# A change to a kernel

A Trainium2 kernel in raw Bass. Each change is traced through the code before it is run; then its result is given, and at the end why.

## The inputs

From the reference program:

~~~python
kernel_name = 'mk_flamingo_gated_d4_seqx_r4_a2a067'
~~~

The reference program's inputs, by name, type and shape:

~~~text
x: float32 [16, 128, 256]
ctx_1024: float32 [16, 128, 256]
fside_Bx1xSxS2_0: float32 [16, 1, 128, 128]
mask_BxSxS2_bk0: bool [16, 128, 128]
mask_BxS2_bk0: bool [16, 128]
g_xattn: float32 [4]
g_ffn: float32 [4]
L0_xattn_Wq: float32 [256, 256]
L0_xattn_bq: float32 [256]
L0_xattn_Wk: float32 [256, 256]
L0_xattn_bk: float32 [256]
L0_xattn_Wv: float32 [256, 256]
L0_xattn_bv: float32 [256]
L0_xattn_Wo: float32 [256, 256]
L0_xattn_bo: float32 [256]
L0_ffn_router_w: float32 [8, 256]
L0_ffn_gate_w: float32 [8, 704, 256]
L0_ffn_up_w: float32 [8, 704, 256]
L0_ffn_down_w: float32 [8, 256, 704]
L1_xattn_Wq: float32 [256, 256]
L1_xattn_bq: float32 [256]
L1_xattn_Wk: float32 [256, 256]
L1_xattn_bk: float32 [256]
L1_xattn_Wv: float32 [256, 256]
L1_xattn_bv: float32 [256]
L1_xattn_Wout: float32 [256, 256]
L1_xattn_bout: float32 [256]
L1_ffn_gate_w: float32 [8, 256]
L1_ffn_gate_bias: float32 [8]
L1_ffn_w1: float32 [8, 512, 256]
L1_ffn_w2: float32 [8, 256, 512]
L1_ffn_w3: float32 [8, 512, 256]
L1_ffn_sw1: float32 [512, 256]
L1_ffn_sw2: float32 [256, 512]
L1_ffn_sw3: float32 [512, 256]
L2_xattn_Wq: float32 [256, 256]
L2_xattn_bq: float32 [256]
L2_xattn_Wk: float32 [256, 256]
L2_xattn_bk: float32 [256]
L2_xattn_Wv: float32 [256, 256]
L2_xattn_bv: float32 [256]
L2_xattn_Wo: float32 [256, 256]
L2_xattn_bo: float32 [256]
L2_ffn_phi_w: float32 [2048, 256]
L2_ffn_phi_b: float32 [2048]
L2_ffn_expert_w: float32 [64, 256, 256]
L2_ffn_expert_b: float32 [64, 256]
L3_xattn_W_Q: float32 [256, 1024]
L3_xattn_W_K: float32 [256, 1024]
L3_xattn_W_V: float32 [256, 1024]
L3_xattn_W_O: float32 [1024, 256]
L3_ffn_Wq: float32 [256, 512]
L3_ffn_bq: float32 [512]
L3_ffn_bn_gamma: float32 [64]
L3_ffn_bn_beta: float32 [64]
L3_ffn_sub_key0: float32 [32, 32]
L3_ffn_sub_key1: float32 [32, 32]
L3_ffn_expert_down: float32 [256, 256]
L3_ffn_expert_up: float32 [256, 256]
~~~

## The kernel

This version passes the check below. Parts that the changes do not touch are left out, as marked.

~~~python
import numpy as np
import concourse.bass as bass
from concourse import mybir
F32, BF16, I32, U8 = mybir.dt.float32, mybir.dt.bfloat16, mybir.dt.int32, mybir.dt.uint8
ALU, ACT, AX = mybir.AluOpType, mybir.ActivationFunctionType, mybir.AxisListType
BYTES = {F32: 4, BF16: 2, I32: 4, U8: 1}
P = 128
B, S, D = 16, 128, 256
T = B * S
KD = D // P
HEADS = 16
EPS = 1e-5
# ... lines 13 to 16 left out
SLOTS = 2048
NEXP, PSLOT = 64, 32
ST = SLOTS // P
QPARTS, KPARTS = (0, 0, 1, 1, 0, 2, 1, 2), (0, 1, 0, 1, 2, 0, 2, 1)
TERMS = len(QPARTS)
QH, QD, NKEY, TOPK = 8, 64, 32, 4
# ... lines 23 to 25 left out
    def up(self):
        self.value += self.unit
        return self.semaphore, self.unit
    def at(self, n):
        return self.semaphore, self.start + n * self.unit
    def now(self):
        return self.semaphore, self.value
class Core:
# ... lines 34 to 36 left out
        self.floor, self.limit, self.at = nc.sbuf_base // 32 * 32 + 32, SBUF_END, 0
        self.ahead = {}
        self.banks = [nc.alloc_psum_tensor(f"bank{i}", [P, 512], F32).ap() for i in range(8)]
        self.freed = [None] * 8
        self.turns, self.turn_bank = 0, {}
        self.x = self.sb("x_residual", [P, B, D])
        self.xn = self.sb("x_normed", [P, B, D])
        self.xnT = self.sb("x_normed_T", [P, KD, T])
# ... lines 45 to 47 left out
        self.before = self.sb("strictly_before", [P, P])
        self.neg_ident = self.sb("minus_identity", [P, P], BF16)
        self.identb = self.sb("identity_bf16", [P, P], BF16)
        self.onesb = self.sb("ones_bf16", [P, P], BF16)
# ... lines 52 to 59 left out
        self.vstep = self.named("vector_step")
# ... lines 61 to 71 left out
        self.xnT_ready = self.named("x_normed_T")
# ... lines 73 to 92 left out
        ap, self.at = self.place(name, shape, dtype, self.at)
        assert self.at <= self.limit, (name, self.at, self.limit)
        return ap
    def dram(self, name, shape, dtype):
        return self.nc.dram_tensor(name, shape, dtype, kind="Internal").ap()
    def take(self, *banks):
        for event in {self.freed[i] for i in banks if self.freed[i]}:
            self.nc.tensor.wait_ge(*event)
        for i in banks:
            self.freed[i] = None
# ... lines 103 to 107 left out
    def transpose(self, out, in_):
        return self.nc.tensor.transpose(out, in_, self.ident)
# ... lines 110 to 132 left out
        self.freed[i] = self.xnT_ready.at(s * B + b + 1)
    def ln_keep(self, s, b):
        a = self.nc.scalar
        bank = self.banks[self.turn_bank["ln", s, b]]
        a.wait_ge(*self.xn_turned.at(s * B + b + 1))
        a.activation(self.xnT[:, :, b * P:(b + 1) * P], bank[:, 0:KD * P].rearrange("p (k t) -> p k t", k=KD),
                     ACT.Copy).then_inc(*self.xnT_ready.up())
# ... lines 140 to 211 left out
class Attention:
    def __init__(self, c, layer, dk, group, scale, mask, tail, ahead):
        self.c, self.layer, self.dk, self.group, self.scale, self.mask = c, layer, dk, group, scale, mask
# ... lines 215 to 222 left out
        c.at = c.floor
# ... lines 224 to 257 left out
        sig = c.named
# ... lines 259 to 270 left out
        self.o_projected = sig("attention_projected")
# ... lines 272 to 285 left out
    def order_projections(self):
        groups, units = B // self.group, 2 * B
        self.first = self.projections(0)
        early = [x for x in self.projections(1) if x[1] != "q"] if self.small else []
        self.early = early
# ... lines 291 to 314 left out
    def pe_project(self, x):
        c, t, (g, kind, m) = self.c, self.c.nc.tensor, x
        tok, i = self.tok, self.c.turn((self.layer, x))
        bank = c.banks[i]
        if kind == "v":
            bi, half = m
# ... lines 321 to 370 left out
        c.freed[0] = c.freed[1] = self.maxed.at(u + 1)
# ... lines 372 to 392 left out
        c.freed[2] = c.freed[3] = self.exped.at(u + 1)
# ... lines 394 to 445 left out
        c.freed[i] = c.ln_var.at((self.s + 1) * B + b + 1)
# ... lines 447 to 477 left out
    def act_project(self, x):
        c, a, (g, kind, m) = self.c, self.c.nc.scalar, x
        bank = c.banks[c.turn_bank[self.layer, x]]
        tok, dst = self.tok, g % 2
        if kind == "v":
            if self.bias:
                return
            bi, half = m
# ... lines 486 to 556 left out
    def dve_project(self, x):
        c, v, (g, kind, m) = self.c, self.c.nc.vector, x
        bank = c.banks[c.turn_bank[self.layer, x]]
# ... lines 560 to 575 left out
        y, part = self.raw[n % 2], self.parts[n // 2 % 2]
# ... lines 577 to 776 left out
class SmallAttention:
    def __init__(self, c, layer, mask, tail, ahead, limit):
        self.c, self.layer, self.mask, self.tail, self.ahead = c, layer, mask, tail, ahead
        self.s, self.group, self.scale = 2 * layer, 4, 0.25
        self.tok = 4 * P
        c.at, c.limit = c.floor, limit
# ... lines 783 to 802 left out
        sig = c.named
# ... lines 804 to 810 left out
        self.o_projected = sig("attention_projected")
# ... lines 812 to 824 left out
        self.first = self.projections(0)
        self.early = [x for x in self.projections(1) if x[1] != "q"]
# ... lines 827 to 841 left out
        bank = c.banks[i]
        c.freed[i] = self.keeper(x)
# ... lines 844 to 880 left out
        c.freed[0] = c.freed[1] = self.maxed.at(u + 1)
# ... lines 882 to 900 left out
        c.freed[2] = c.freed[3] = self.exped.at(u + 1)
# ... lines 902 to 912 left out
        for part in range(2):
# ... lines 914 to 930 left out
        c.freed[i] = c.ln_var.at((self.s + 1) * B + b + 1)
# ... lines 932 to 963 left out
        bank = c.banks[c.turn_bank[self.layer, x]]
# ... lines 965 to 1009 left out
        bank = c.banks[c.turn_bank[self.layer, x]]
# ... lines 1011 to 1028 left out
    def dve_normalize(self, b):
        c, v = self.c, self.c.nc.vector
        bank = c.banks[4 + b % 2]
# ... lines 1032 to 1034 left out
        sums = bank[:, KD * P:2 * KD * P]
        if self.mask:
            v.tensor_scalar(self.recips, sums, 1e-30, None, ALU.max).then_inc(*c.vstep.up())
            v.wait_ge(*c.vstep.now())
            sums = self.recips
# ... lines 1040 to 1154 left out
class Moe:
# ... lines 1156 to 1189 left out
        c, topk, blocks, sig = self.c, self.topk, self.blocks, self.c.named
        self.front = front
        c.at = c.floor
# ... lines 1193 to 1195 left out
        self.back = [c.high("gathered", [P, D]) for _ in range(self.nb)]
# ... lines 1197 to 1241 left out
        c.freed[o] = self.cols_kept.at(i + 1)
# ... lines 1243 to 1278 left out
        c.freed[o] = self.y_kept.at(s + 1)
    def pe(self):
# ... lines 1281 to 1283 left out
        t.wait_ge(*c.xnT_ready.at((self.s + 1) * B))
# ... lines 1285 to 1294 left out
        c.freed[0] = c.freed[1] = self.pos_set.at(self.topk)
# ... lines 1296 to 1305 left out
    def act(self):
        c, a = self.c, self.c.nc.scalar
        if self.shared:
            a.wait_ge(*self.prob_made.at(1))
            a.activation(self.prob, self.logits, ACT.Exp).then_inc(*self.prob_made.up())
# ... lines 1311 to 1324 left out
    def act_cols(self, i):
# ... lines 1326 to 1329 left out
        a.activation(self.cols[i % 2], c.banks[c.turn_bank[self.layer, "block", i]][:, 0:KD * P].rearrange("p (k t) -> p k t", k=KD),
                     ACT.Copy).then_inc(*self.cols_kept.up())
    def dve_first_max(self, values, pick):
        c, v = self.c, self.c.nc.vector
        spread = lambda m: m[:, :, None].to_broadcast([P, B, 8])
        v.tensor_reduce(self.top, values, AX.X, ALU.max).then_inc(*c.vstep.up())
        v.wait_ge(*c.vstep.now())
        v.tensor_tensor(self.equal, values, spread(self.top), ALU.is_equal).then_inc(*c.vstep.up())
# ... lines 1338 to 1340 left out
        v.tensor_reduce(self.top, self.equal, AX.X, ALU.max).then_inc(*c.vstep.up())
        v.wait_ge(*c.vstep.now())
        v.tensor_tensor(pick, self.equal, spread(self.top), ALU.is_equal).then_inc(*c.vstep.up())
        v.wait_ge(*c.vstep.now())
    def dve_softmax(self):
        c, v = self.c, self.c.nc.vector
        spread = lambda m: m[:, :, None].to_broadcast([P, B, 8])
        v.tensor_reduce(self.top, self.logits, AX.X, ALU.max).then_inc(*c.vstep.up())
        v.wait_ge(*c.vstep.now())
        v.tensor_tensor(self.logits, self.logits, spread(self.top), ALU.subtract).then_inc(*self.prob_made.up())
        v.wait_ge(*self.prob_made.at(2))
        v.tensor_reduce(self.top, self.prob, AX.X, ALU.add).then_inc(*c.vstep.up())
        v.wait_ge(*c.vstep.now())
        v.reciprocal(self.top, self.top).then_inc(*c.vstep.up())
        v.wait_ge(*c.vstep.now())
        v.tensor_tensor(self.prob, self.prob, spread(self.top), ALU.mult).then_inc(*c.vstep.up())
        v.wait_ge(*c.vstep.now())
        v.tensor_tensor(self.logits, self.prob, self.bias8[:, None, :].to_broadcast([P, B, 8]), ALU.add).then_inc(*c.vstep.up())
        v.wait_ge(*c.vstep.now())
    def dve_choose(self, n):
        c, v = self.c, self.c.nc.vector
        self.dve_first_max(self.logits, self.picks[n])
        if n + 1 < self.topk:
            v.tensor_scalar(self.tmp8, self.picks[n], BIG, None, ALU.mult).then_inc(*c.vstep.up())
            v.wait_ge(*c.vstep.now())
            v.tensor_tensor(self.logits, self.logits, self.tmp8, ALU.subtract).then_inc(*c.vstep.up())
            v.wait_ge(*c.vstep.now())
        if self.shared:
            v.tensor_tensor(self.tmp8, self.prob, self.picks[n], ALU.mult).then_inc(*c.vstep.up())
            v.wait_ge(*c.vstep.now())
            v.tensor_reduce(self.tw[n], self.tmp8, AX.X, ALU.add).then_inc(*c.vstep.up())
# ... lines 1372 to 1374 left out
    def dve_places(self):
# ... lines 1376 to 1383 left out
        v.tensor_tensor(self.more, self.upto[:, :, B - 1:B].to_broadcast([P, 8, B]), self.step, ALU.is_gt).then_inc(*c.vstep.up())
        v.wait_ge(*c.vstep.now())
        v.tensor_reduce(self.nblk, self.more, AX.X, ALU.add).then_inc(*c.vstep.up())
        v.wait_ge(*c.vstep.now())
        v.tensor_tensor(self.upto, self.upto, self.total, ALU.subtract).then_inc(*c.vstep.up())
        v.tensor_tensor_scan(self.end, self.ones8, self.nblk, 0.0, ALU.mult, ALU.add).then_inc(*c.vstep.up())
        v.wait_ge(*c.vstep.now())
        v.tensor_tensor(self.base, self.end, self.nblk, ALU.subtract).then_inc(*c.vstep.up())
        v.tensor_tensor(self.past, self.index, self.end[:, None, :].to_broadcast([P, blocks, 8]), ALU.is_ge).then_inc(*c.vstep.up())
        v.wait_ge(*c.vstep.now())
        v.tensor_scalar(self.base, self.base, float(P), None, ALU.mult).then_inc(*c.vstep.up())
        v.tensor_reduce(self.eid, self.past, AX.X, ALU.add).then_inc(*c.vstep.up())
# ... lines 1396 to 1401 left out
        v.tensor_tensor(self.rank, self.rank, self.base[:, None, :].to_broadcast([P, B, 8]), ALU.add).then_inc(*c.vstep.up())
        v.wait_ge(*c.vstep.now())
        for n in range(self.topk):
            v.tensor_tensor(self.tmp8, self.rank, self.picks[n], ALU.mult).then_inc(*c.vstep.up())
            v.wait_ge(*c.vstep.now())
            v.tensor_reduce(self.pos[n], self.tmp8, AX.X, ALU.add).then_inc(*c.vstep.up())
# ... lines 1408 to 1425 left out
        bank = c.banks[4 + s % 2][:, 0:D]
# ... lines 1427 to 1454 left out
    def pool(self):
        c, g, n = self.c, self.c.nc.gpsimd, self.blocks
        g.wait_ge(*self.front.o_projected.at(B))
# ... lines 1458 to 1476 left out
    def pool_gather(self, m):
# ... lines 1478 to 1481 left out
        g.indirect_dma_start(self.back[m % self.nb], None, self.ys,
# ... lines 1483 to 1490 left out
    def sp_load_weights(self, i):
# ... lines 1492 to 1497 left out
        q.dma_start(self.weights[i % self.nw], self.c.d[f"L{self.layer}_experts"][bass.ds(row, P), :]).then_inc(
            *self.w_loaded[i % self.nw].up())
    def sp(self):
        c, q, blocks = self.c, self.c.nc.sync, self.blocks
        q.wait_ge(*self.tables_set.at(4))
        half = blocks * P // (2 * P)
        q.dma_start(self.xs[0:half * 2 * P, :].rearrange("(p n r) d -> p n (r d)", p=P, r=2),
                    self.zeros[:, None, :].to_broadcast([P, half, 2 * D])).then_inc(*self.zeroed.up())
        if blocks % 2:
            q.dma_start(self.xs[half * 2 * P:, :], self.zeros[:, 0:D]).then_inc(*self.zeroed.up())
# ... lines 1508 to 1526 left out
    def tail_dve(self, k):
        c, v = self.c, self.c.nc.vector
        if k < B:
            for n in range(self.topk):
# ... lines 1531 to 1536 left out
                v.scalar_tensor_tensor(c.x[:, k, :], self.back[m % self.nb], scale, c.x[:, k, :],
# ... lines 1538 to 1550 left out
    def tail_act(self, k):
        if 2 <= k < B + 2:
            self.c.ln_keep(self.s + 1, k - 2)
class BiasParts:
    def __init__(self, c):
        self.c = c
        c.limit = SBUF_END
        self.y, self.part = c.high("slot_bias", [ST, P]), c.high("slot_bias_parts", [ST, 3, P], BF16)
        self.dram = c.dram("phi_b_parts", [3, SLOTS], BF16)
        self.loaded, self.split, self.stored = (c.named("slot_bias_loaded", 16), c.named("slot_bias_split"),
                                                c.named("slot_bias_stored", 16))
    def dve(self):
        v, c = self.c.nc.vector, self.c
        v.wait_ge(*self.loaded.at(1))
        for n in range(3):
            v.tensor_copy(self.part[:, n, :], self.y).then_inc(*(self.split if n == 2 else c.vstep).up())
            if n < 2:
                v.wait_ge(*c.vstep.now())
                v.tensor_tensor(self.y, self.y, self.part[:, n, :], ALU.subtract).then_inc(*c.vstep.up())
                v.wait_ge(*c.vstep.now())
    def sp(self):
# ... lines 1572 to 1574 left out
        q.dma_start(self.dram.rearrange("n (s p) -> s n p", p=P), self.part).then_inc(*self.stored.up())
        q.wait_ge(*self.stored.at(1))
class Soft:
    s = 5
    def __init__(self, c):
        self.c = c
        c.limit = SBUF_END
        self.phi, self.phi_at = c.high("phiT", [P, KD, SLOTS]), c.limit
        self.phib = c.high("phi_b_parts", [3, SLOTS], BF16)
        self.low = c.limit
        self.phi_loaded = c.named("phi_loaded", 16)
    def ahead_dve(self):
        pass
    def ahead_sp(self):
        q = self.c.nc.sync
        q.dma_start(self.phib, self.c.bias_parts.dram).then_inc(*self.phi_loaded.up())
# ... lines 1591 to 1630 stand in the diff
        self.stats_made, self.slot_rstd = sig("slot_stats"), sig("slot_rstd")
# ... lines 1632 to 1656 stand in the diff
        c, t = self.c, self.c.nc.tensor
        tiles = range(gp * self.group, (gp + 1) * self.group)
        n = gp * (ST // 2) + j // 2
        o = 4 + n % 2
        c.take(o)
        t.wait_ge(*self.disp_made.at(tiles[-1] + 1))
        for i in range(2):
            for b in tiles:
                mm = t.matmul(c.banks[o][:, i * D:(i + 1) * D], self.disp[b % self.nd][:, (j + i) * P:(j + i + 1) * P],
                              c.xn[:, b, :], start=b == tiles[0], stop=b == tiles[-1])
        mm.then_inc(*self.sums_made.up())
        c.freed[o] = self.sums_kept.at(n + 1)
    def pe_turn_slots(self, s):
# ... lines 1670 to 1675 left out
        c.freed[i] = self.xtT_kept.at(s + 1)
    def pe_expert(self, s):
        c, t = self.c, self.c.nc.tensor
        o = s % 2
        c.take(o)
        t.wait_ge(*self.ew_loaded[s % self.ne].at(s // self.ne + 1))
        t.wait_ge(*self.xtT_kept.at(s + 1))
        for j in range(4):
            for k in range(KD):
                mm = t.matmul(c.banks[o][j * PSLOT:(j + 1) * PSLOT, 0:D], self.xtT[:, k, s * P + j * PSLOT:s * P + (j + 1) * PSLOT],
                              self.ew[s % self.ne][:, j, k, :], start=k == 0, stop=k == KD - 1)
        mm.then_inc(*self.expert_made.up())
        c.freed[o] = self.yt_made.at(s + 1)
# ... lines 1689 to 1705 stand in the diff
                self.pe_turn_slots(2 * n - 3)
# ... lines 1707 to 1752 stand in the diff
                    a.wait_ge(*self.normed.at(s + 1))
                    if s >= 4:
                        a.wait_ge(*self.slot_turned.at(s - 3))
                    a.activation(self.xt[s % 4], self.acc[:, s, :], ACT.Tanh).then_inc(*self.tanhed.up())
            if n >= 2:
                for s in (2 * n - 4, 2 * n - 3):
                    bank = c.banks[c.turn_bank["slots", s]]
# ... lines 1760 to 1799 stand in the diff
        target, src = self.acc[:, j:j + 2, :], c.banks[4 + n % 2].rearrange("p (s d) -> p s d", d=D)
        v.wait_ge(*self.sums_made.at(n + 1))
        if gp == 0:
            v.tensor_copy(target, src).then_inc(*self.sums_kept.up())
        else:
            v.wait_ge(*self.sums_kept.at(n + 1 - ST // 2))
            v.tensor_tensor(target, target, src, ALU.add).then_inc(*self.sums_kept.up())
# ... lines 1807 to 1816 left out
    def dve_slot_norm(self, j):
        v = self.c.nc.vector
        v.wait_ge(*self.slot_rstd.at(j // 2 + 1))
        for s in (j, j + 1):
            v.tensor_scalar(self.acc[:, s, :], self.acc[:, s, :], self.smv[:, s, 0:1], self.srs[:, s:s + 1],
                            ALU.subtract, ALU.mult).then_inc(*self.normed.up())
# ... lines 1823 to 1839 stand in the diff
            if n >= 4:
                for s in (2 * n - 8, 2 * n - 7):
                    if s == 0:
# ... lines 1843 to 1849 stand in the diff
                v.wait_ge(*self.combined.at(b + 1))
                c.update(b, c.banks[4 + b % 2][:, 0:D], 6)
                v.wait_ge(*c.vstep.now())
                c.ln_stats(b)
    def pool(self):
        c, g = self.c, self.c.nc.gpsimd
# ... lines 1856 to 1873 stand in the diff
            g.tensor_scalar(self.sve[:, j:j + 2, None], self.smv[:, j:j + 2, 1:2], EPS, None, ALU.add).then_inc(*c.gstep.up())
            g.wait_ge(*c.gstep.now())
            g.tensor_tensor(self.srs[:, j:j + 2], self.sve[:, j:j + 2], c.half_power[:, 0:2], ALU.pow).then_inc(*self.slot_rstd.up())
        for b in range(B):
            c.ln_power(self.s + 1, b)
    def sp_load_expert(self, s):
        q = self.c.nc.sync
        if s >= self.ne:
            q.wait_ge(*self.expert_made.at(s - self.ne + 1))
        q.dma_start(self.ew[s % self.ne], self.c.d["expert_w"][s]).then_inc(*self.ew_loaded[s % self.ne].up())
# ... lines 1884 to 1906 stand in the diff
    def all_taken(self, engine):
        pass
    def tail_pe(self, k):
        pass
    def tail_act(self, k):
# ... lines 1912 to 1916 left out
class Peer:
    s = 7
    QT, NG = QH * QD // P, 2 * QH
    def __init__(self, c):
        self.c = c
        c.limit, c.at = SBUF_END, c.floor
        t = c.tmp
        self.wq, self.down, self.up = t("wq", [P, KD, QH * QD]), t("downT", [P, KD, D]), t("up", [P, 2, D])
# ... lines 1925 to 1931 left out
    def ahead_sp(self):
        q, d = self.c.nc.sync, self.c.d
        q.wait_ge(*self.front.projected.at(len(self.front.place_of)))
# ... lines 1935 to 1945 left out
        c, sig, QT, NG = self.c, self.c.named, self.QT, self.NG
        c.at = self.weights_end
# ... lines 1948 to 1986 left out
    def misc(self, key):
        c = self.c
        i = c.turn_bank["peer", key] = 4 + self.misc_n % 2
        self.misc_n += 1
        c.take(i)
        return c.banks[i]
    def misc_bank(self, key):
        return self.c.banks[self.c.turn_bank["peer", key]]
    def pe_gelu(self, n):
        c, t, (g, m) = self.c, self.c.nc.tensor, self.gelus[n]
        c.take(n % 4)
        for k in range(KD):
            mm = t.matmul(c.banks[n % 4], self.down[:, k, m * P:(m + 1) * P], c.xnT[:, k, g * 512:(g + 1) * 512],
                          start=k == 0, stop=k == KD - 1)
        mm.then_inc(*self.gelu_made.up())
        c.freed[n % 4] = self.gelu_kept.at(n + 1)
    def pe_scores(self, b):
        c, t = self.c, self.c.nc.tensor
        sbank, nbank = b % 2, 2 + b % 2
        c.take(sbank)
# ... lines 2007 to 2010 left out
        c.freed[sbank] = self.s_kept.at(b + 1)
        c.take(nbank)
# ... lines 2013 to 2016 left out
        c.freed[nbank] = self.n_kept.at(b + 1)
    def pe_experts(self, b):
        t = self.c.nc.tensor
        bank = self.misc(("experts", b))
# ... lines 2021 to 2029 left out
        bank = self.misc(("out", b))
# ... lines 2031 to 2035 left out
    def pe(self):
# ... lines 2037 to 2039 left out
        for g in range(4):
            t.wait_ge(*c.xnT_ready.at(self.s * B + 4 * g + 4))
# ... lines 2042 to 2049 left out
        bank = self.misc("keys")
# ... lines 2051 to 2055 left out
        bank = self.misc("moments")
# ... lines 2057 to 2084 left out
    def act(self):
        c, a, QT = self.c, self.c.nc.scalar, self.QT
        a.wait_ge(*self.front.o_projected.at(B))
# ... lines 2088 to 2095 left out
        a.activation(self.kT, self.misc_bank("keys")[:, 0:P], ACT.Copy).then_inc(*self.kT_kept.up())
# ... lines 2097 to 2101 left out
        for b in range(B):
# ... lines 2103 to 2105 left out
            a.activation(self.ex, self.ex, ACT.Exp).then_inc(*self.ex_made.up())
    def dve_tables(self):
        c, v = self.c, self.c.nc.vector
        v.wait_ge(*self.front.o_projected.at(B))
# ... lines 2110 to 2112 left out
        v.tensor_reduce(self.kn, self.keysq, AX.X, ALU.add).then_inc(*c.vstep.up())
# ... lines 2114 to 2120 left out
        v.tensor_reduce(self.blocks32, c.ident.rearrange("p (i c) -> p i c", c=32), AX.X, ALU.add).then_inc(*self.tables_set.up())
# ... lines 2122 to 2127 left out
    def dve_query_stats(self):
# ... lines 2129 to 2145 left out
        v.tensor_tensor(self.var, self.mom[:, 1:2], self.var, ALU.subtract).then_inc(*c.vstep.up())
# ... lines 2147 to 2153 left out
        v.tensor_tensor(self.sh, self.beta, self.sh, ALU.subtract).then_inc(*self.shift_made.up())
# ... lines 2155 to 2158 left out
    def dve_choice(self, b):
        c, v, NG = self.c, self.c.nc.vector, self.NG
        spread = lambda m: m[:, :, None].to_broadcast([P, NG, NKEY])
# ... lines 2162 to 2169 left out
        v.tensor_tensor(s, c.banks[b % 2].rearrange("p (g k) -> p g k", k=NKEY), spread(self.inv[b % 2]), ALU.mult).then_inc(*self.s_kept.up())
# ... lines 2171 to 2177 left out
        v.tensor_tensor(self.g4, self.v8[:, :, 0:TOPK], kth.to_broadcast([P, NG, TOPK]), ALU.is_gt).then_inc(*c.vstep.up())
# ... lines 2179 to 2181 left out
        v.tensor_reduce(self.need, self.g4, AX.X, ALU.add).then_inc(*c.vstep.up())
# ... lines 2183 to 2189 left out
        v.tensor_tensor(self.cnt, self.cnt, spread(self.need), ALU.is_le).then_inc(*c.vstep.up())
# ... lines 2191 to 2198 left out
        v.tensor_reduce(self.zsum, s, AX.X, ALU.add).then_inc(*c.vstep.up())
        v.wait_ge(*c.vstep.now())
        v.reciprocal(self.zsum, self.zsum).then_inc(*self.z_made.up())
# ... lines 2202 to 2215 left out
    def dve_rest(self, b):
# ... lines 2217 to 2221 left out
        v.tensor_reduce(self.restw[b % 2], halves[:, 0, :, D // NKEY:], AX.XY, ALU.add).then_inc(*self.rest_made.up())
# ... lines 2223 to 2235 left out
    def pool_norms(self, b):
        c, g = self.c, self.c.nc.gpsimd
        g.wait_ge(*self.n_kept.at(b + 1))
        g.tensor_tensor(self.inv[b % 2], self.inv[b % 2], c.half_power[:, 0:1].to_broadcast([P, self.NG]), ALU.pow).then_inc(*self.inv_made.up())
    def pool(self):
        c, g, NG, rows = self.c, self.c.nc.gpsimd, self.NG, D // NKEY
        spread = lambda m: m[:, :, None].to_broadcast([P, NG, NKEY])
        g.wait_ge(*self.front.o_projected.at(B))
# ... lines 2244 to 2252 left out
        for b in range(B):
# ... lines 2254 to 2257 left out
            g.tensor_tensor(self.ex, s, self.v8[:, :, 0:1].to_broadcast([P, NG, NKEY]), ALU.subtract).then_inc(*self.less_made.up())
# ... lines 2259 to 2261 left out
            g.tensor_tensor(s, s, spread(self.zsum), ALU.mult).then_inc(*self.w_made.up())
            halves = s.rearrange("p (h c) k -> p c h k", c=2)
            first = halves[:, 0, :, 0:rows][:, :, :, None].to_broadcast([P, QH, rows, NKEY])
# ... lines 2265 to 2285 left out
def program(nc, d, out):
# ... lines 2287 to 2291 left out
    front = SmallAttention(c, 0, False, begin, moe0, c.limit)
# ... lines 2293 to 2296 left out
    front = SmallAttention(c, 1, True, moe0, moe1, moe0.attention_limit)
# ... lines 2298 to 2301 left out
    front = SmallAttention(c, 2, False, moe1, soft, moe1.attention_limit)
# ... lines 2303 to 2310 left out
    front = Attention(c, 3, 64, 2, 0.125, "keys", soft, peer)
    peer.front = front
# ... lines 2313 to 2338 left out
        n, inter, _ = gate.shape
# ... lines 2340 to 2373 left out
~~~

## The check

Each version is built for the chip and then run in the instruction-level simulator with its race detector on. The run must end, and the outputs must be finite and agree with the reference within bounds. A version can fail by a data race, a semaphore race, a deadlock, NaN or inf, wrong values, a read of memory that it has not written, or a refusal by the build. The simulator fills memory that was never written with NaN and refuses most reads of bytes that still belong to an earlier tile.

## Change 1, to the kernel above

~~~diff
--- before.py
+++ after.py
@@ -1591,40 +1591,41 @@
         q.dma_start(self.phi, self.c.d["phiT"]).then_inc(*self.phi_loaded.up())
     def begin(self, front):
         c, sig, self.front = self.c, self.c.named, front
-        self.group, self.nd, self.ne = 4, 6, 3
+        self.group, self.nd, self.ne, self.nl, self.nc = 4, 8, 7, 3, 3
         c.at, c.limit = c.floor, self.low
         t = c.tmp
         self.acc = t("slot_sums", [P, ST, D])
         disp_at = c.at
         self.disp = [t("dispatch", [P, SLOTS]) for _ in range(self.nd)]
         lg_at = c.at
-        self.lg = [t("slot_logits", [P, SLOTS]) for _ in range(2)]
-        comb_at = c.at
-        self.comb = [t("combine", [P, SLOTS]) for _ in range(3)]
-        self.combT = t("combineT", [P, ST, P])
-        self.gmax, self.gsum = t("expert_max", [P, NEXP]), t("expert_sum", [P, NEXP])
+        self.lg = [t("slot_logits", [P, SLOTS]) for _ in range(self.nl)]
+        early = [t("expert_w", [P, 4, KD, D])]
+        self.gmax, self.gsum = t("expert_max", [P, NEXP], BF16), t("expert_sum", [P, NEXP])
         self.smax, self.ssum = t("slot_max", [P, PSLOT]), t("slot_sum", [P, PSLOT])
         self.xt = [t("slots_normed", [P, D]) for _ in range(4)]
         self.sst, self.smv = t("slot_stats", [P, ST, 6]), t("slot_mean_var", [P, ST, 2])
         self.sve, self.srs = t("slot_var_eps", [P, ST]), t("slot_rstd", [P, ST])
-        self.ct_dram = c.dram("combineT_rows", [B, P, ST * P], F32)
+        self.comb_dram = c.dram("combine_exp_rows", [B, P, SLOTS], F32)
         c.limit = SBUF_END
         c.at = self.phi_at
         self.xtT = t("slots_normed_T", [P, KD, SLOTS])
-        c.at = lg_at
+        c.at = lg_at + 4 * SLOTS
         self.yt = t("slot_outputs", [P, ST, D])
-        c.at = comb_at
-        self.ew = [t("expert_w", [P, 4, KD, D]) for _ in range(self.ne)]
         c.at = disp_at
-        self.ctl = [t("combineT_load", [P, ST, P]) for _ in range(3)]
+        spare = c.xnT.rearrange("p k t -> p (k t)").rearrange("p (n j k d) -> p n j k d", n=2, j=4, k=KD)
+        self.ew = early + [spare[:, n] for n in range(2)] + [t("expert_w", [P, 4, KD, D]) for _ in range(4)]
+        self.combT = [t("combineT", [P, ST, P]) for _ in range(2)]
+        self.back = [self.lg[0]] + self.disp[6:8]
         self.logits_made, self.logits_kept = sig("slot_logits"), sig("slot_logits_kept")
         self.slot_maxed = sig("slot_maxima")
+        self.group_maxed = sig("expert_maxima")
         self.less_expert, self.less_slot = sig("logits_less_expert_max"), sig("logits_less_slot_max")
         self.disp_exped, self.comb_exped = sig("dispatch_exp"), sig("combine_exp")
         self.disp_made = sig("dispatch_weights")
-        self.comb_summed, self.comb_made = sig("combine_sums"), sig("combine_weights")
+        self.comb_stored = [sig(f"combine_stored{i}", 16) for i in range(self.nc)]
+        self.comb_loaded = [sig(f"combine_loaded{i}", 16) for i in range(3)]
+        self.comb_made = sig("combine_weights")
         self.comb_turned, self.combT_kept = sig("combine_turned"), sig("combineT")
-        self.combT_stored = sig("combineT_stored", 16)
         self.sums_made, self.sums_kept = sig("slot_sums"), sig("slot_sums_kept")
         self.bias_loaded = sig("slot_expert_bias", 16)
         self.ew_loaded = [sig(f"slot_expert_w{i}", 16) for i in range(self.ne)]
@@ -1632,25 +1633,47 @@
         self.normed, self.tanhed = sig("slots_normed"), sig("slots_tanh")
         self.slot_turned, self.xtT_kept = sig("slots_turned"), sig("slots_T")
         self.expert_made, self.yt_made = sig("slot_expert"), sig("slot_output")
-        self.ct_loaded = [sig(f"combineT_loaded{i}", 16) for i in range(3)]
         self.combined = sig("slots_combined")
-    def pe_logits(self, b):
+    def pe_logits(self, b, j):
         c, t = self.c, self.c.nc.tensor
-        t.wait_ge(*c.xnT_ready.at(self.s * B + b + 1))
+        if j == 0:
+            t.wait_ge(*c.xnT_ready.at(self.s * B + b + 1))
+        c.take(j)
+        cs = slice(j * 512, (j + 1) * 512)
+        for k in range(KD):
+            t.matmul(c.banks[j], c.xnT[:, k, b * P:(b + 1) * P], self.phi[:, k, cs], start=k == 0, stop=False)
+        t.matmul(c.banks[j], c.onesb[0:3, 0:P], self.phib[:, cs], start=False, stop=True).then_inc(*self.logits_made.up())
+    def pe_less_max(self, b, j):
+        c, t, n = self.c, self.c.nc.tensor, NEXP // 4
+        t.wait_ge(*self.group_maxed.at(4 * b + j + 1))
+        t.matmul(c.banks[j].rearrange("p (n s) -> p n s", s=PSLOT), c.neg_ident,
+                 self.gmax[:, n * j:n * j + n, None].to_broadcast([P, n, PSLOT]), start=False, stop=True,
+                 skip_group_check=True).then_inc(*self.less_expert.up())
+        c.freed[j] = self.disp_exped.at(4 * b + j + 1)
+    def sums_of_step(self, b):
+        gp, r = b // self.group, b % self.group
+        if r == self.group - 1:
+            return ([(gp - 1, 14)] if gp else []) + [(gp, 0)]
+        return [(gp - 1, 4 * r + 2), (gp - 1, 4 * r + 4)] if gp else []
+    def pe_tile(self, b, between):
         for j in range(4):
-            c.take(j)
-            cs = slice(j * 512, (j + 1) * 512)
-            for k in range(KD):
-                t.matmul(c.banks[j], c.xnT[:, k, b * P:(b + 1) * P], self.phi[:, k, cs], start=k == 0, stop=False)
-            t.matmul(c.banks[j], c.onesb[0:3, 0:P], self.phib[:, cs], start=False, stop=True).then_inc(*self.logits_made.up())
-            c.freed[j] = self.logits_kept.at(4 * b + j + 1)
+            self.pe_logits(b, j)
+            if j >= 2:
+                self.pe_less_max(b, j - 2)
+        first = between[:1] if len(between) == 2 else []
+        for work in first:
+            self.pe_sums(*work)
+        for j in range(2, 4):
+            self.pe_less_max(b, j)
+        for work in between[len(first):]:
+            self.pe_sums(*work)
     def pe_turn_combine(self, b):
         c, t = self.c, self.c.nc.tensor
         t.wait_ge(*self.comb_made.at(b + 1))
         for n in range(ST // 4):
             i = c.turn(("combine", b, n))
             for j in range(4):
-                mm = c.transpose(c.banks[i][:, j * P:(j + 1) * P], self.comb[b % 3][:, (4 * n + j) * P:(4 * n + j + 1) * P])
+                mm = c.transpose(c.banks[i][:, j * P:(j + 1) * P], self.back[b % 3][:, (4 * n + j) * P:(4 * n + j + 1) * P])
             mm.then_inc(*self.comb_turned.up())
             c.freed[i] = self.combT_kept.at(4 * b + n + 1)
     def pe_sums(self, gp, j):
@@ -1689,17 +1712,15 @@
     def pe(self):
         c, t, half = self.c, self.c.nc.tensor, ST // 2
         t.wait_ge(*self.phi_loaded.at(2))
-        self.pe_logits(0)
-        for b in range(B + 2):
+        self.pe_tile(0, [])
+        for b in range(B):
             if b + 1 < B:
-                self.pe_logits(b + 1)
-            if self.group <= b < B and b % self.group in (0, 1):
-                for j in range(half * (b % self.group), half * (b % self.group) + half, 2):
-                    self.pe_sums(b // self.group - 1, j)
-            if b >= 2:
-                self.pe_turn_combine(b - 2)
+                self.pe_tile(b + 1, self.sums_of_step(b))
+            else:
+                for work in self.sums_of_step(b):
+                    self.pe_sums(*work)
         for n in range(half + 4):
-            if n < half:
+            if 1 <= n < half:
                 self.pe_sums(B // self.group - 1, 2 * n)
             if 2 <= n <= half + 1:
                 self.pe_turn_slots(2 * n - 4)
@@ -1707,46 +1728,57 @@
             if n >= 4:
                 self.pe_expert(2 * n - 8)
                 self.pe_expert(2 * n - 7)
+        self.pe_turn_combine(0)
         t.wait_ge(*self.yt_made.at(ST))
         for b in range(B + 2):
+            if b + 1 < B:
+                self.pe_turn_combine(b + 1)
             if b >= 2:
                 c.ln_turn(self.s + 1, b - 2)
             if b < B:
                 o = 4 + b % 2
                 c.take(o)
-                t.wait_ge(*self.ct_loaded[b % 3].at(b // 3 + 1))
+                t.wait_ge(*self.combT_kept.at(4 * b + 4))
                 for s in range(ST):
-                    mm = t.matmul(c.banks[o][:, 0:D], self.ctl[b % 3][:, s, :], self.yt[:, s, :], start=s == 0, stop=s == ST - 1)
+                    mm = t.matmul(c.banks[o][:, 0:D], self.combT[b % 2][:, s, :], self.yt[:, s, :], start=s == 0, stop=s == ST - 1)
                 mm.then_inc(*self.combined.up())
                 c.freed[o] = c.ln_var.at((self.s + 1) * B + b + 1)
-    def act_logits(self, b):
+    def act_logits(self, b, j):
+        a = self.c.nc.scalar
+        if b >= self.nl and j == 0:
+            a.wait_ge(*self.comb_stored[b % self.nc].at(b // self.nc))
+        a.wait_ge(*self.logits_made.at(4 * b + j + 1))
+        a.activation(self.lg[b % self.nl][:, j * 512:(j + 1) * 512], self.c.banks[j], ACT.Copy).then_inc(*self.logits_kept.up())
+    def act_dispatch(self, b, j):
+        a = self.c.nc.scalar
+        if b >= self.nd and j == 0:
+            a.wait_ge(*self.sums_made.at(((b - self.nd) // self.group + 1) * (ST // 2)))
+        a.wait_ge(*self.less_expert.at(4 * b + j + 1))
+        a.activation(self.disp[b % self.nd][:, j * 512:(j + 1) * 512], self.c.banks[j], ACT.Exp).then_inc(*self.disp_exped.up())
+    def act_combine(self, b):
+        a = self.c.nc.scalar
+        a.wait_ge(*self.less_slot.at(b + 1))
+        a.activation(self.lg[b % self.nl], self.lg[b % self.nl], ACT.Exp).then_inc(*self.comb_exped.up())
+    def act_turn_combine(self, b):
         c, a = self.c, self.c.nc.scalar
-        if b >= 2:
-            a.wait_ge(*self.less_expert.at(b - 1))
-            a.wait_ge(*self.less_slot.at(b - 1))
-        for j in range(4):
-            a.wait_ge(*self.logits_made.at(4 * b + j + 1))
-            a.activation(self.lg[b % 2][:, j * 512:(j + 1) * 512], c.banks[j], ACT.Copy).then_inc(*self.logits_kept.up())
+        for n in range(ST // 4):
+            bank = c.banks[c.turn_bank["combine", b, n]]
+            a.wait_ge(*self.comb_turned.at(4 * b + n + 1))
+            if b >= 2 and n == 0:
+                a.wait_ge(*self.combined.at(b - 1))
+            a.activation(self.combT[b % 2][:, 4 * n:4 * n + 4, :], bank.rearrange("p (s t) -> p s t", t=P),
+                         ACT.Copy).then_inc(*self.combT_kept.up())
     def act(self):
         c, a, half = self.c, self.c.nc.scalar, ST // 2
         a.wait_ge(*self.front.o_projected.at(B))
-        self.act_logits(0)
-        for b in range(B + 2):
-            if b + 1 < B:
-                self.act_logits(b + 1)
-            if b < B:
-                a.wait_ge(*self.less_expert.at(b + 1))
-                a.activation(self.disp[b % self.nd], self.disp[b % self.nd], ACT.Exp).then_inc(*self.disp_exped.up())
-                a.wait_ge(*self.less_slot.at(b + 1))
-                a.activation(self.comb[b % 3], self.comb[b % 3], ACT.Exp).then_inc(*self.comb_exped.up())
-            if b >= 2:
-                for n in range(ST // 4):
-                    bank = c.banks[c.turn_bank["combine", b - 2, n]]
-                    a.wait_ge(*self.comb_turned.at(4 * (b - 2) + n + 1))
-                    if b >= 3 and n == 0:
-                        a.wait_ge(*self.combT_stored.at(b - 2))
-                    a.activation(self.combT[:, 4 * n:4 * n + 4, :], bank.rearrange("p (s t) -> p s t", t=P),
-                                 ACT.Copy).then_inc(*self.combT_kept.up())
+        for b in range(B):
+            for j in range(4):
+                self.act_logits(b, j)
+            for j in range(4):
+                self.act_dispatch(b, j)
+                if b >= 1 and j == 1:
+                    self.act_combine(b - 1)
+        self.act_combine(B - 1)
         for n in range(1, half + 2):
             if n <= half:
                 for s in (2 * n - 2, 2 * n - 1):
@@ -1760,40 +1792,46 @@
                     a.wait_ge(*self.slot_turned.at(s + 1))
                     a.activation(self.xtT[:, :, s * P:(s + 1) * P], bank[:, 0:KD * P].rearrange("p (k t) -> p k t", k=KD),
                                  ACT.Copy).then_inc(*self.xtT_kept.up())
-        for b in range(B):
-            c.ln_keep(self.s + 1, b)
-    def dve_weights(self, b):
-        c, v = self.c, self.c.nc.vector
-        by_expert = lambda m: m.rearrange("p (n s) -> p n s", s=PSLOT)
-        by_slot = lambda m: m.rearrange("p (n s) -> p s n", s=PSLOT)
-        spread = lambda m: m[:, :, None].to_broadcast([P, NEXP, PSLOT])
-        L, W = self.lg[b % 2], self.disp[b % self.nd]
-        v.wait_ge(*self.logits_kept.at(4 * b + 4))
+        self.act_turn_combine(0)
+        for b in range(B + 2):
+            if b + 1 < B:
+                self.act_turn_combine(b + 1)
+            if b >= 2:
+                c.ln_keep(self.s + 1, b - 2)
+    def dve_expert_max(self, b, j):
+        c, v, n = self.c, self.c.nc.vector, NEXP // 4
+        v.wait_ge(*self.logits_kept.at(4 * b + j + 1))
+        if b >= 1:
+            v.wait_ge(*self.less_expert.at(4 * b - 3 + j))
+        v.tensor_reduce(self.gmax[:, n * j:n * j + n], self.lg[b % self.nl][:, j * 512:(j + 1) * 512].rearrange("p (n s) -> p n s", s=PSLOT),
+                        AX.X, ALU.max).then_inc(*self.group_maxed.up())
+    def dve_slot_max(self, b):
+        v = self.c.nc.vector
         if b >= 1:
             v.wait_ge(*self.less_slot.at(b))
-        v.tensor_reduce(self.smax, by_slot(L), AX.X, ALU.max).then_inc(*self.slot_maxed.up())
-        v.tensor_reduce(self.gmax, by_expert(L), AX.X, ALU.max).then_inc(*c.vstep.up())
-        if b >= self.nd:
-            gp = (b - self.nd) // self.group
-            v.wait_ge(*self.sums_made.at((gp + 1) * (ST // 2)))
-        v.wait_ge(*c.vstep.now())
-        v.tensor_tensor(by_expert(W), by_expert(L), spread(self.gmax), ALU.subtract).then_inc(*self.less_expert.up())
-        if b >= 1:
-            self.dve_combine_sums(b - 1)
-        v.wait_ge(*self.disp_exped.at(b + 1))
-        v.tensor_reduce(self.gsum, by_expert(W), AX.X, ALU.add).then_inc(*c.vstep.up())
-        v.wait_ge(*c.vstep.now())
-        v.reciprocal(self.gsum, self.gsum).then_inc(*c.vstep.up())
-        v.wait_ge(*c.vstep.now())
-        v.tensor_tensor(by_expert(W), by_expert(W), spread(self.gsum), ALU.mult).then_inc(*self.disp_made.up())
-    def dve_combine_sums(self, b):
+        v.tensor_reduce(self.smax, self.lg[b % self.nl].rearrange("p (n s) -> p s n", s=PSLOT), AX.X, ALU.max).then_inc(*self.slot_maxed.up())
+    def dve_dispatch(self, b, h):
+        c, v, n = self.c, self.c.nc.vector, NEXP // 2
+        part = self.disp[b % self.nd][:, h * SLOTS // 2:(h + 1) * SLOTS // 2].rearrange("p (n s) -> p n s", s=PSLOT)
+        sums = self.gsum[:, h * n:(h + 1) * n]
+        v.wait_ge(*self.disp_exped.at(4 * b + 2 * h + 2))
+        v.tensor_reduce(sums, part, AX.X, ALU.add).then_inc(*c.vstep.up())
+        v.wait_ge(*c.vstep.now())
+        v.reciprocal(sums, sums).then_inc(*c.vstep.up())
+        v.wait_ge(*c.vstep.now())
+        v.tensor_tensor(part, part, sums[:, :, None].to_broadcast([P, n, PSLOT]), ALU.mult).then_inc(*(self.disp_made if h else c.vstep).up())
+    def dve_combine(self, b):
         c, v = self.c, self.c.nc.vector
-        v.wait_ge(*self.comb_exped.at(b + 1))
+        m = self.back[b % 3]
+        v.wait_ge(*self.comb_loaded[b % 3].at(b // 3 + 1))
         if b >= 1:
             v.wait_ge(*self.comb_made.at(b))
-        v.tensor_reduce(self.ssum, self.comb[b % 3].rearrange("p (n s) -> p s n", s=PSLOT), AX.X, ALU.add).then_inc(*c.vstep.up())
-        v.wait_ge(*c.vstep.now())
-        v.reciprocal(self.ssum, self.ssum).then_inc(*self.comb_summed.up())
+        v.tensor_reduce(self.ssum, m.rearrange("p (n s) -> p s n", s=PSLOT), AX.X, ALU.add).then_inc(*c.vstep.up())
+        v.wait_ge(*c.vstep.now())
+        v.reciprocal(self.ssum, self.ssum).then_inc(*c.vstep.up())
+        v.wait_ge(*c.vstep.now())
+        v.tensor_tensor(m.rearrange("p (n s) -> p n s", s=PSLOT), m.rearrange("p (n s) -> p n s", s=PSLOT),
+                        self.ssum[:, None, :].to_broadcast([P, NEXP, PSLOT]), ALU.mult).then_inc(*self.comb_made.up())
     def dve_sums(self, gp, j):
         c, v = self.c, self.c.nc.vector
         n = gp * (ST // 2) + j // 2
@@ -1823,17 +1861,24 @@
     def dve(self):
         c, v, half = self.c, self.c.nc.vector, ST // 2
         v.wait_ge(*self.front.o_projected.at(B))
-        for b in range(B + 1):
-            if b < B:
-                self.dve_weights(b)
-            if b == B:
-                self.dve_combine_sums(B - 1)
-            if self.group <= b < B and b % self.group in (0, 1):
-                for j in range(half * (b % self.group), half * (b % self.group) + half, 2):
-                    self.dve_sums(b // self.group - 1, j)
+        for j in range(4):
+            self.dve_expert_max(0, j)
+        self.dve_slot_max(0)
+        for b in range(B):
+            self.dve_dispatch(b, 0)
+            if b + 1 < B:
+                self.dve_expert_max(b + 1, 0)
+            self.dve_dispatch(b, 1)
+            if b + 1 < B:
+                for j in range(1, 4):
+                    self.dve_expert_max(b + 1, j)
+                self.dve_slot_max(b + 1)
+            for work in self.sums_of_step(b):
+                self.dve_sums(*work)
         for n in range(half + 4):
+            if 1 <= n < half:
+                self.dve_sums(B // self.group - 1, 2 * n)
             if n < half:
-                self.dve_sums(B // self.group - 1, 2 * n)
                 self.dve_slot_stats(2 * n)
             if 1 <= n <= half:
                 self.dve_slot_norm(2 * n - 2)
@@ -1843,7 +1888,12 @@
                         v.wait_ge(*self.bias_loaded.at(4))
                     v.wait_ge(*self.expert_made.at(s + 1))
                     v.tensor_tensor(self.yt[:, s, :], self.yt[:, s, :], c.banks[s % 2][:, 0:D], ALU.add).then_inc(*self.yt_made.up())
+            if n == half + 1:
+                self.dve_combine(0)
+        self.dve_combine(1)
         for b in range(B + 1):
+            if b + 2 < B:
+                self.dve_combine(b + 2)
             if b >= 1:
                 c.ln_apply(self.s + 1, b - 1)
             if b < B:
@@ -1856,18 +1906,12 @@
         by_expert = lambda m: m.rearrange("p (n s) -> p n s", s=PSLOT)
         spread = lambda m: m[:, None, :].to_broadcast([P, NEXP, PSLOT])
         g.wait_ge(*self.front.o_projected.at(B))
-        for b in range(B + 1):
-            if b < B:
-                g.wait_ge(*self.logits_kept.at(4 * b + 4))
-                g.wait_ge(*self.slot_maxed.at(b + 1))
-                if b >= 3:
-                    g.wait_ge(*self.comb_turned.at(4 * (b - 2)))
-                g.tensor_tensor(by_expert(self.comb[b % 3]), by_expert(self.lg[b % 2]), spread(self.smax),
-                                ALU.subtract).then_inc(*self.less_slot.up())
-            if b >= 1:
-                m = by_expert(self.comb[(b - 1) % 3])
-                g.wait_ge(*self.comb_summed.at(b))
-                g.tensor_tensor(m, m, spread(self.ssum), ALU.mult).then_inc(*self.comb_made.up())
+        for b in range(B):
+            g.wait_ge(*self.logits_kept.at(4 * b + 4))
+            g.wait_ge(*self.slot_maxed.at(b + 1))
+            g.wait_ge(*self.group_maxed.at(4 * b + 4))
+            m = by_expert(self.lg[b % self.nl])
+            g.tensor_tensor(m, m, spread(self.smax), ALU.subtract).then_inc(*self.less_slot.up())
         for n in range(ST // 2):
             j = 2 * n
             g.wait_ge(*self.stats_made.at(j + 2))
@@ -1884,23 +1928,33 @@
     def sp_load_combine(self, b):
         q = self.c.nc.sync
         if b >= 3:
-            q.wait_ge(*self.combined.at(b - 2))
-        q.dma_start(self.ctl[b % 3].rearrange("p s t -> p (s t)"), self.ct_dram[b]).then_inc(*self.ct_loaded[b % 3].up())
+            q.wait_ge(*self.comb_turned.at(4 * (b - 2)))
+        q.dma_start(self.back[b % 3], self.comb_dram[b]).then_inc(*self.comb_loaded[b % 3].up())
     def sp(self):
         c, q = self.c, self.c.nc.sync
+        q.wait_ge(*self.front.o_projected.at(B))
+        self.sp_load_expert(0)
         for b in range(B):
-            q.wait_ge(*self.combT_kept.at(4 * (b + 1)))
-            q.dma_start(self.ct_dram[b], self.combT.rearrange("p s t -> p (s t)")).then_inc(*self.combT_stored.up())
-        q.wait_ge(*self.less_expert.at(B))
-        q.wait_ge(*self.less_slot.at(B))
-        for j in range(4):
-            q.dma_start(self.yt[j * PSLOT:(j + 1) * PSLOT, :, :],
-                        c.d["expert_b"][j].rearrange("(a s) d -> a s d", a=1).to_broadcast([PSLOT, ST, D])).then_inc(*self.bias_loaded.up())
-        for s in range(ST):
+            if b == B - 1:
+                q.wait_ge(*self.logits_made.at(4 * B))
+                for s in range(1, 3):
+                    self.sp_load_expert(s)
+                q.wait_ge(*self.comb_stored[1].at(5))
+                q.wait_ge(*self.comb_stored[2].at(5))
+                for j in range(4):
+                    q.dma_start(self.yt[j * PSLOT:(j + 1) * PSLOT, :, :],
+                                c.d["expert_b"][j].rearrange("(a s) d -> a s d", a=1).to_broadcast([PSLOT, ST, D])).then_inc(*self.bias_loaded.up())
+            q.wait_ge(*self.comb_exped.at(b + 1))
+            q.dma_start(self.comb_dram[b], self.lg[b % self.nl]).then_inc(*self.comb_stored[b % self.nc].up())
+        q.wait_ge(*self.sums_made.at((B // self.group - 1) * (ST // 2)))
+        for s in range(3, self.ne):
+            self.sp_load_expert(s)
+        q.wait_ge(*self.comb_stored[0].at(6))
+        self.sp_load_combine(0)
+        for s in range(self.ne, ST):
             self.sp_load_expert(s)
         q.wait_ge(*self.sums_made.at(B // self.group * (ST // 2)))
-        q.wait_ge(*self.combT_stored.at(B))
-        for b in range(B):
+        for b in range(1, B):
             self.sp_load_combine(b)
     def attention_may_begin(self, engine):
         engine.wait_ge(*self.c.xnT_ready.at((self.s + 2) * B))
~~~

### Trace

1. The diff in order.
   - `begin`: `nd` 6→8, `ne` 3→7, `lg` 2→3. `comb` goes. `gmax` becomes BF16. `yt` sits on `lg[1:3]`. `ew` is one early tile, two in `c.xnT`, four on `disp[0:4]`. `combT` sits on `disp[4:6]`. `back` is `lg[0]`, `disp[6]`, `disp[7]`. New semaphores are added.
   - PE: logits and `pe_less_max` in banks 0-3, sums in banks 4/5 spread over steps, combine transposes moved to the end.
   - ACT: copy, Exp from PSUM, in-place combine Exp, late `combT` copies.
   - DVE: quarter maxima, half dispatches, `dve_combine`.
   - Pool: in-place subtract on `lg`.
   - SP: raw combine rows to DRAM and back, expert and bias loads moved earlier.

2. Space in `begin`. New: 16384 (acc) + 65536 (disp) + 24576 (lg) + 8192 (early) + 128 + 256 + 128 + 128 + 4096 + 384 + 128 + 64 + 64 = 120064 bytes. Old: 16384 + 49152 + 16384 + 24576 + 8192 + 256 + 256 + 128 + 128 + 4096 + 640 = 120192. The new total is 128 bytes smaller, so it fits. `lg_at + 4 * SLOTS` adds 8192 bytes, exactly one `lg`; `yt` is 16384 bytes, two of them. One expert tile is 4*2*256*4 = 8192 bytes, one `disp` slot, and `xnT`'s 16384 bytes hold two.

3. Does `pe_less_max` add onto the logits? The first matmul of bank j has `start=True` and covers 512 columns on all partitions, and the bits remain set after `stop`. The Trainium skill's PSUM page says a matmul without `first_mm` then adds, and that a synchronised read mid-group is allowed. The operands are both bf16: minus identity and 16 maxima broadcast over 32 slots, 512 columns. A rounded maximum shifts numerator and sum of one expert softmax alike, so the weights stay right. The value question closes.

4. Bank j ordering: PE logits → `logits_made` → ACT copy → `logits_kept` → DVE `dve_expert_max` → `group_maxed` → PE less → `less_expert` → ACT Exp → `disp_exped`. `c.freed[j] = self.disp_exped.at(4 * b + j + 1)` guards the next `take(j)`. For b=1, j=0 it waits 1. Every pair is ordered, so no bank conflict. DVE's overwrite of `gmax` quarter j waits `less_expert.at(4 * b - 3 + j)`; for b=1, j=0 that is 1, the reader of tile 0.

5. Can the first trips lock? PE tile 0 issues logits 0,1,2, less 0, logits 3, less 1, 2, 3. Less 0 needs only ACT copy 0 and DVE max 0. ACT then runs Exp 0..3. DVE dispatch(0,0) waits `disp_exped` 2 and max(1,0) waits `logits_kept` 5, whose ACT copy needs bank 0 free at `disp_exped` 1. All move forward.

6. Sums: b=3 gives (0,0); b=4 gives (0,2),(0,4); b=5 (0,6),(0,8); b=6 (0,10),(0,12); b=7 (0,14),(1,0). All eight evens, with n rising, on PE and DVE alike. b=15 gives (2,14),(3,0), and the final loops start at n=1. Could ACT at b=8 lock? It waits `sums_made` 8 before Exp(8,0). PE issues (0,14) after less(8,1) and before less(8,2). Those need only ACT copies of tile 8, issued before that wait, and DVE maxima behind dispatch(7). Bank 5 was released by sum n=5 in step 6. No cycle. At b=12 the value 16 is met by (1,14) likewise.

7. `lg` reuse: for b=3, ACT waits `comb_stored[0].at(1)`, the store of tile 0, issued after `comb_exped` 1 at ACT step 1. Pool's in-place subtract waits `logits_kept`, `slot_maxed` and `group_maxed` at 4b+4, so both DVE readers are done. `smax` is rewritten only after `less_slot.at(b)`. Combine Exp waits `less_slot`. Two stores on one semaphore never overlap, because the later tile's copy waited for the earlier store. Closed.

8. SP at b=15: `logits_made.at(64)` means all reads of `xnT` ended before experts 1 and 2 land there. Stores of index 1 are tiles 1,4,7,10,13, five; index 2 has 2,5,8,11,14, five. So `yt` overwrites finished rows while tile 15 is in `lg[0]`. Tile 14's Exp is in ACT step 15 and depends on no SP action after store 12. Expert 0's early tile is written after `o_projected.at(B)`, the same gate as the old `combT` at those same offsets.

9. Experts 3..6 cover `disp[0:4]`, tiles 8..11; `sums_made.at(24)` covers groups 0..2. Experts 7..15 wait `expert_made(s-6)`. Load of combine 0 waits `comb_stored[0].at(6)`, tiles 0,3,...,15, exactly six, so both DRAM row and `lg[0]` are settled. Loads 1 and 2 reach `disp[6]` and `disp[7]` after `sums_made` 32. DVE's `dve_combine(0)` at n=9 needs only load 0, which SP issues before expert 7, so no cycle.

10. The tail. PE turn(b+1) needs DVE combine(b+1), done in DVE trip b-1, which ends on `combined(b)` from PE trip b-1. ACT turn(2) waits `combined.at(1)`, PE trip 0, before it overwrites `combT[0]`. Load 3 waits `comb_turned` 4; DVE combine(3) in trip 1 follows. Load 15 waits 52, turn(12). `combT` on `disp[4:6]` is first written after `comb_turned` 1, behind all sums on PE, whose matmuls complete in order. `ln_keep` overwrites `xnT` only after `xn_turned`, behind the last expert matmul. Closed.

11. Same-engine dependencies: DVE reduce, reciprocal and multiply are separated by `vstep` waits. The first half's multiply is covered by the second half's `c.vstep.now()` before `disp_made`. `gsum` half 1 is rewritten a tile later, with waited instructions between; the Trainium skill says the next Vector op is held by the drain, its warning concerning reads of fresh data.

12. Legality: Pool touches SBUF only, DMA never PSUM, ACT writes SBUF. The maximum written as BF16 is not a sum; whether the builder objects is not printed. Semaphores grow by 6 net (11 added, 5 removed); the allocator is left out.

13. Weighing: no printed line leaves a race or cycle. The riskiest new access is expert weights loaded over `xnT`, closed by `q.wait_ge(*self.logits_made.at(4 * B))`. The remaining doubt is the BF16 reduction at build and the left-out allocator. The forecast is a pass.

Verdict before the run: it passes the check (chance of passing: 81 in 100).

### Result

The version passed the check. It also gave the right result on a Trainium2 chip.

## Why change 1 passed

A near version deadlocked:

~~~text
DeadlockException: Deadlock detected!
simulate(): machine quiescent with 7 timeline(s) still parked — deadlock:
  Core 0: PE waits for DVE, DVE waits for ACT, ACT waits for PE.
  Core 0: PE is stuck at I-14480 (Matmult, kernel.py:1649): picks (Sem147) is 37 and must be >= 38. DVE I-16622 (TensorReduce, kernel.py:1803) would add 1, but comes 1 instruction after I-16621, where DVE is stuck; 28 more instructions would add to it.
[cut]
~~~

From that version to this one:

~~~diff
--- before.py
+++ after.py
@@ -1651,4 +1651,9 @@
                  skip_group_check=True).then_inc(*self.less_expert.up())
         c.freed[j] = self.disp_exped.at(4 * b + j + 1)
+    def sums_of_step(self, b):
+        gp, r = b // self.group, b % self.group
+        if r == self.group - 1:
+            return ([(gp - 1, 14)] if gp else []) + [(gp, 0)]
+        return [(gp - 1, 4 * r + 2), (gp - 1, 4 * r + 4)] if gp else []
     def pe_tile(self, b, between):
         for j in range(4):
@@ -1656,9 +1661,10 @@
             if j >= 2:
                 self.pe_less_max(b, j - 2)
-        for work in between[:1]:
+        first = between[:1] if len(between) == 2 else []
+        for work in first:
             self.pe_sums(*work)
         for j in range(2, 4):
             self.pe_less_max(b, j)
-        for work in between[1:]:
+        for work in between[len(first):]:
             self.pe_sums(*work)
     def pe_turn_combine(self, b):
@@ -1709,12 +1715,11 @@
         self.pe_tile(0, [])
         for b in range(B):
-            sums = [(b // self.group - 1, 4 * (b % self.group) + 2 * j) for j in range(2)] if b >= self.group else []
             if b + 1 < B:
-                self.pe_tile(b + 1, sums)
+                self.pe_tile(b + 1, self.sums_of_step(b))
             else:
-                for work in sums:
+                for work in self.sums_of_step(b):
                     self.pe_sums(*work)
         for n in range(half + 4):
-            if n < half:
+            if 1 <= n < half:
                 self.pe_sums(B // self.group - 1, 2 * n)
             if 2 <= n <= half + 1:
@@ -1770,10 +1775,8 @@
             for j in range(4):
                 self.act_logits(b, j)
-                if j >= 2:
-                    self.act_dispatch(b, j - 2)
-            if b >= 1:
-                self.act_combine(b - 1)
-            for j in range(2, 4):
+            for j in range(4):
                 self.act_dispatch(b, j)
+                if b >= 1 and j == 1:
+                    self.act_combine(b - 1)
         self.act_combine(B - 1)
         for n in range(1, half + 2):
@@ -1871,10 +1874,10 @@
                     self.dve_expert_max(b + 1, j)
                 self.dve_slot_max(b + 1)
-            if b >= self.group:
-                for j in range(2):
-                    self.dve_sums(b // self.group - 1, 4 * (b % self.group) + 2 * j)
+            for work in self.sums_of_step(b):
+                self.dve_sums(*work)
         for n in range(half + 4):
+            if 1 <= n < half:
+                self.dve_sums(B // self.group - 1, 2 * n)
             if n < half:
-                self.dve_sums(B // self.group - 1, 2 * n)
                 self.dve_slot_stats(2 * n)
             if 1 <= n <= half:
~~~

The most fragile place is tile 8. `act_dispatch(8, 0)` reuses `disp[0]` and waits for `sums_made` 8, whose last increment is sum (0,14).

In the near version (0,14) came from `for work in between[1:]`, after `pe_less_max(8, 3)`. That matmul needs `group_maxed` 36, so DVE needs the ACT copy of (8,3). ACT issued that copy after `act_dispatch(8, 0)`. This closes the message's ring: PE waits for DVE, DVE for ACT, ACT for PE.

The printed 37 and 38 fit a semaphore that starts at 2, since `at` adds `self.start`: 35 maxima are done, the 36th is missing, and 36 + 28 = 64. The start value and ACT's stuck instruction are not printed, so these two are likely.

Two edits cut the ring. `sums_of_step(7)` returns [(0,14), (1,0)], and `first` places (0,14) after `pe_less_max(8, 1)` and before `pe_less_max(8, 2)`. ACT now issues all four `act_logits` before any `act_dispatch`. By the code either one would break this ring; each alone was not run. The deciding rule comes from the code: each engine's waits block everything behind them. At tile 12, (1,14) gives 16 in the same way.

The trace in hindsight. Step 6 decided it: it placed (0,14) before less(8,2), with tile 8's copies ahead of ACT's wait.

Step 11 is false in "the Trainium skill says the next Vector op is held by the drain". The page adds that a next op that is not held starts earlier. The reduce, reciprocal and multiply chain rests on the `vstep` waits.

The byte totals 120064 and 120192, the store counts, and 11 semaphores added against 5 removed all recount correctly. Step 12 left the BF16 maximum and the left-out allocator open; the pass settles both for the build. Step 13 named the `xnT` load as riskiest, though the near version broke at step 6's wait.

To carry over. When work is spread between the tiles of a pipeline, find the last increment that a buffer-reuse wait needs. Check that its producer is not queued behind an instruction that needs later work from the waiting engine.
